# A change to a kernel

A Trainium2 kernel in raw Bass. Each change is traced through the code before it is run; then its result is given, and at the end why.

## The inputs

From the reference program:

~~~python
kernel_name = 'mk_decoder_preln_d2_seqx_r8_70d83c'
~~~

The reference program's inputs, by name, type and shape:

~~~text
x: float32 [8, 56, 128]
ctx_768: float32 [8, 1500, 96]
L0_attn_qkv_w: float32 [384, 128]
L0_attn_qkv_b: float32 [384]
L0_attn_kn_g: float32 [8]
L0_attn_kn_b: float32 [8]
L0_attn_vn_g: float32 [8]
L0_attn_vn_b: float32 [8]
L0_attn_temperature: float32 [16, 1, 1]
L0_attn_attn_bias: float32 [16, 8, 8]
L0_attn_p1_w: float32 [128, 128]
L0_attn_p1_b: float32 [128]
L0_attn_p2_w: float32 [128, 128]
L0_attn_p2_b: float32 [128]
L0_xattn_Wq: float32 [128, 128]
L0_xattn_bq: float32 [128]
L0_xattn_Wk: float32 [96, 128]
L0_xattn_bk: float32 [128]
L0_xattn_Wv: float32 [96, 128]
L0_xattn_bv: float32 [128]
L0_xattn_Wo: float32 [128, 128]
L0_xattn_bo: float32 [128]
L0_ffn_w_gate: float32 [384, 128]
L0_ffn_w_up: float32 [384, 128]
L0_ffn_w_down: float32 [128, 384]
L1_attn_Wp: float32 [128, 256]
L1_attn_bp: float32 [256]
L1_attn_g1: float32 [4, 256]
L1_attn_Whg: float32 [4, 256, 768]
L1_attn_bhg: float32 [4, 768]
L1_attn_Wo: float32 [4, 384, 256]
L1_attn_bo: float32 [4, 256]
L1_attn_g2: float32 [4, 256]
L1_attn_gf: float32 [256]
L1_attn_Wf: float32 [256, 128]
L1_attn_bf: float32 [128]
L1_xattn_g_x: float32 [128]
L1_xattn_b_x: float32 [128]
L1_xattn_g_c: float32 [96]
L1_xattn_b_c: float32 [96]
L1_xattn_Wq: float32 [128, 1024]
L1_xattn_Wk: float32 [96, 1024]
L1_xattn_Wv: float32 [96, 1024]
L1_xattn_Wo: float32 [1024, 128]
L1_ffn_w_gate: float32 [512, 128]
L1_ffn_w_up: float32 [512, 128]
L1_ffn_w_down: float32 [128, 512]
~~~

## The kernel

This version passes the check below. Parts that the changes do not touch are left out, as marked.

~~~python
import math
from contextlib import ExitStack
import concourse.bass as bass
from concourse import mybir
F32 = mybir.dt.float32
F32R = mybir.dt.float32r
BF16 = mybir.dt.bfloat16
I32 = mybir.dt.int32
ALU = mybir.AluOpType
ACT = mybir.ActivationFunctionType
AX = mybir.AxisListType
B, Q, C = 8, 56, 128
N = B * Q
TOK = 112
TT = N // TOK
S, CC = 1500, 96
KT, KP = 12, 125
CA = CC + 1
H = 16
# ... lines 20 to 22 left out
D0, D1 = 8, 64
CLAMP = 10000.0
EPS = 1e-5
MAGIC = 1.5 * 2.0 ** 23
HID, DI = 256, 384
L = 4
I0, I1 = 384, 512
# ... lines 30 to 40 left out
VECTORS = [("L0_attn_qkv_b", 3), ("L0_attn_p1_b", 1), ("L0_attn_p2_b", 1), ("L0_xattn_bq", 1), ("L0_xattn_bo", 1),
# ... lines 42 to 45 left out
ROWS = sum(k for _, k in VECTORS)
# ... lines 47 to 52 left out
def decoder_kernel(nc, p, out):
    with ExitStack() as ctx:
        def sb(name, shape, dt=F32):
            return ctx.enter_context(nc.sbuf_tensor(name, shape, dt))
        made = {}
        def on(name):
            if name not in made:
                made[name] = ctx.enter_context(nc.semaphore(name))
            return made[name]
        ps = ctx.enter_context(nc.psum_tensor("ps", [128, 8 * 512], F32))
        def bank(n, cols=512, at=0):
            return ps[:, 512 * n + at:512 * n + at + cols]
# ... lines 65 to 69 left out
        ones = sb("ones", [128, 128])
        headmask = sb("headmask", [128, H])
# ... lines 72 to 79 left out
        X = sb("X", [128, N])
        Y = sb("Y", [128, N])
        Ypad = sb("Ypad", [128, B, 64])
# ... lines 83 to 85 left out
        T1 = sb("T1", [128, N])
        T2 = sb("T2", [128, N])
        Q0 = sb("Q0", [128, N])
# ... lines 89 to 93 left out
        vrows = sb("vrows", [ROWS, 128])
        vcols = sb("vcols", [128, ROWS])
        def vec(name, k=0, n=1):
            return vcols[:, ROW_OF[name] + k:ROW_OF[name] + k + n]
# ... lines 98 to 100 left out
        kv_brow = sb("kv_brow", [128, 256])
        kv_g8 = sb("kv_g8", [128, 2, 2, 8])
        kv_gb = HH[:, :, :].rearrange("p k n -> p (k n)")[:, 0:512].rearrange("p (m c) -> p m c", m=2)
        temp_col = sb("temp_col", [128, 1])
        ab8 = sb("ab8", [128, 8])
        tempmask = sb("tempmask", [128, 128])
        biasbd = sb("biasbd", [128, 128])
        qkvT = sb("qkvT", [128, 384])
# ... lines 109 to 114 left out
        kv0_w = sb("kv0_w", [CA, 2, 128])
        q0_w = sb("q0_w", [128, 128])
        o0_w = sb("o0_w", [128, 128])
        KG = [sb("KG", [128, H, CA])] * 2
        VO = [sb("VO", [CA, H, 128])] * 2
# ... lines 120 to 127 left out
        VM = turned[:, 0:H * CA].rearrange("p (h c) -> p h c", h=H)
# ... lines 129 to 159 left out
        f0_w = raw[:, 0:1152].rearrange("p (n j k) -> p n j k", n=3, j=12)
        f0_s = sb("f0_s", [128, 2, 36])
        f0T = sb("f0T", [128, 3, 384])
        f1_w = raw[:, 1152:2688].rearrange("p (n c) -> p n c", n=3)
        f1_b = raw[:, 2688:3456].bitcast(BF16).rearrange("p (n c) -> p n c", n=3)
        f1T = sb("f1T", [128, 3, 4, 128], BF16)
        f1_s = sb("f1_s", [128, 3, 3])
# ... lines 167 to 194 left out
        def _(sp):
# ... lines 196 to 199 left out
            for n, w in enumerate(("k", "v")):
                sp.dma_start(kv0_w[0:CC, n, :], p["L0_xattn_W" + w]).then_inc(on("x0_loaded"), 16)
                sp.dma_start(kv0_w[CC:CA, n, :], p["L0_xattn_b" + w].rearrange("(a n) -> a n", a=1)).then_inc(on("x0_loaded"), 16)
            sp.dma_start(q0_w[:, :], p["L0_xattn_Wq"]).then_inc(on("x0_loaded"), 16)
            sp.dma_start(o0_w[:, :], p["L0_xattn_Wo"]).then_inc(on("x0_loaded"), 16)
            load_ctx(sp, 0)
            load_ctx(sp, 1)
            for n, w in enumerate(("up", "gate")):
                sp.dma_start(f0_w[:, n].rearrange("p (t j) k -> p t (j k)", t=3),
                             p["L0_ffn_w_" + w].rearrange("(t p) c -> p t c", p=128)).then_inc(on("f0_loaded"), 16)
            sp.dma_start(f0_w[:, 2].rearrange("p j k -> p (j k)"), p["L0_ffn_w_down"]).then_inc(on("f0_loaded"), 16)
            for n, w in enumerate(("gate", "up")):
                sp.dma_start(f1_w[:, n].rearrange("p (t c) -> p t c", t=4),
                             p["L1_ffn_w_" + w].rearrange("(t p) c -> p t c", p=128)).then_inc(on("f1_loaded"), 16)
            sp.dma_start(f1_w[:, 2], p["L1_ffn_w_down"]).then_inc(on("f1_loaded"), 16)
# ... lines 215 to 228 left out
            sp.wait_ge(on("vo_made"), 2)
# ... lines 230 to 238 left out
        def _(pool):
            step = [0]
            def link(ins):
                step[0] += 1
                ins.then_inc(on("pool_step"), 1)
                pool.wait_ge(on("pool_step"), step[0])
# ... lines 245 to 250 left out
            pool.memset(vrows[:, :], 0.0).then_inc(on("vrows_clear"), 1)
            pool.wait_ge(on("vrows_clear"), 1)
            diagonal(ident[:, :], 1.0)
            link(pool.tensor_scalar(center[:, :], ident[:, :], -1.0 / C, None, ALU.add))
            link(pool.memset(mean128[:, :], 1.0 / C))
            link(pool.memset(col_eps[:, :], EPS))
            link(pool.memset(Ypad[:, :, :], 0.0))
            diagonal(identb[:, :], 1.0)
            diagonal(negident[:, :], -1.0)
            link(pool.memset(headmask[:, :], 1.0))
            link(pool.affine_select(out=headmask[:, :], in_=headmask[:, :], compare_op=ALU.is_ge, fill=0.0, base=0,
                                    pattern=[[-D0, H]], channel_multiplier=1))
            link(pool.affine_select(out=headmask[:, :], in_=headmask[:, :], compare_op=ALU.is_ge, fill=0.0, base=D0 - 1,
                                    pattern=[[D0, H]], channel_multiplier=-1))
            link(pool.memset(ones[:, :], 1.0))
# ... lines 266 to 277 left out
        def _(pe):
            pe.wait_ge(on("const_ready"), 1)
            mm = pe.matmul
            def flip(dst, src, idn=ident):
                k = src.shape[0]
                return pe.transpose(dst, src, idn[0:k, 0:k])
            pe.wait_ge(on("x_loaded"), 16)
# ... lines 285 to 292 stand in the diff
            for t in range(2):
                last = flip(bank(2, 128, 128 * t), p_w[:, t, :])
# ... lines 295 to 306 stand in the diff
                pe.wait_ge(on("ln_squared"), n + 1)
                mm(bank(1, N), mean128[:, :], SQ[:, 0, :], start=True, stop=True).then_inc(on("ln_var"), 1)
# ... lines 309 to 320 stand in the diff
            last.then_inc(on("kvk_made"), 1)
            pe.wait_ge(on("kvm_ready"), 1)
            pe.wait_ge(on("q0_ready"), 1)
            for b in range(B):
                last = mm(bank(1, Q, Q * b), KVM[:, 4 * (b % 2) + b // 2, :], Q0[:, Q * b:Q * b + Q], start=True, stop=True)
            last.then_inc(on("att_made"), 1)
            pe.wait_ge(on("att_ready"), 1)
            mm(bank(2, N), pT[:, 0:128], T1[:, :], start=True, stop=True).then_inc(on("p1_made"), 1)
            pe.wait_ge(on("gelu_ready"), 1)
            mm(bank(3, N), pT[:, 128:256], T2[:, :], start=True, stop=True).then_inc(on("p2_made"), 1)
            def heads_q(l, src):
                for h in range(H):
                    if h >= 4:
                        pe.wait_ge(on("qt_copied%d" % (h % 2)), (l * H + h - 4) // 2 + 1)
                    mm(bank(h % 4, N)[0:CA, :], KG[l][:, h, :], src, start=True, stop=True).then_inc(on("qt_made"), 1)
            def prep(l, b, step, first=False):
                g = l * B + b
                what, r = step
                if what == "turn":
# ... lines 340 to 343 left out
                    if b >= 1:
                        if g >= 2 and r == 0:
                            pe.wait_ge(on("den_inverse"), g - 1)
                        elif g >= 2:
                            pe.wait_ge(on("u_normal"), g - 1)
                    for j in range(4):
                        last = flip(bank((r + 2) % 3 if b else 4 + r, KP, KP * j)[0:CA, :], CX[g % 2][:, 4 * r + j, :])
                    last.then_inc(on("ct_made"), 1)
                if what == "rows":
# ... lines 353 to 358 stand in the diff
                    if r == NR - 1:
                        pe.wait_ge(on("q_size"), g + 1)
                        pe.wait_ge(on("c_size"), g + 1)
                        for n in range(NR):
                            mm(bank(2, 1, EDGE_AT + n), q_size[:, 128 * n:128 * n + 128], c_size[:, 0:1], start=True, stop=True)
                    for j in range(3):
                        last = mm(bank(at + j, 500), QH[g % 2][:, 128 * r:128 * r + 128], CTH[g % 2][:, 500 * j:500 * j + 500], start=True, stop=True)
                    last.then_inc(on("rows_made"), 1)
                if what == "shift":
                    pe.wait_ge(on("max_final"), g + 1)
                    for r in range(NR):
                        last = mm(ps[0:KP, 128 * r:128 * r + 128], MX[g % 2][:, r:r + 1].to_broadcast([128, KP]), negident[:, :], start=True, stop=True)
# ... lines 371 to 374 left out
            def scores(l, b, i):
# ... lines 376 to 385 left out
                mm(dst, ch, qh, start=True, stop=False)
                mm(dst, ch, ql, start=False, stop=False)
                mm(dst, cl, qh, start=False, stop=True).then_inc(on("s_made"), 1)
            def values(l, b, i):
# ... lines 390 to 398 left out
                mm(bank(6 + half, n)[0:CA, :], CX[(l * B + b) % 2][:, kt, :], P[:, g % PB, 0:n],
                   start=(kt == 0), stop=(kt == KT - 1)).then_inc(on("p_used"), 1)
            def finish(l, b, what):
                g = l * B + b
                if what == "den":
                    pe.wait_ge(on("u_copied"), 2 * (g + 1))
                    for r in range(NR):
                        last = mm(bank(2, 1, r), UB[:, 128 * r:128 * r + 128], pick_den[:, :], start=True, stop=True)
                    last.then_inc(on("den_made"), 1)
                if what == "spread":
                    pe.wait_ge(on("den_inverse"), g + 1)
                    for r in range(NR):
# ... lines 411 to 416 stand in the diff
                        pe.wait_ge(on("f0_copied"), 1)
# ... lines 418 to 427 stand in the diff
                    for t in range(4):
                        last = flip(bank(6 + n % 2, 64, 64 * t).bitcast(BF16), f1_b[:, n, 128 * t:128 * t + 128], identb)
                    last.then_inc(on("f1_made"), 1)
            def attend(l):
                for step in list(PREP[l].values())[3:]:
                    if l == 0 and step == ("rows", 2):
                        mlp_weights()
# ... lines 435 to 445 left out
                    values(l, B - 1, i)
                for what in FINISH.values():
                    finish(l, B - 1, what)
            norm(1, X[:, :])
            pe.wait_ge(on("y_ready"), 1)
# ... lines 451 to 457 stand in the diff
            for h in range(H):
                last = mm(bank(2, N), VO[0][:, h, :], QT[:, :, Q * h:Q * h + Q], start=(h == 0), stop=(h == H - 1))
            last.then_inc(on("xo_made"), 1)
            for h in range(H):
                mm(bank(3, B), VO[0][:, h, :], um[:, :], start=(h == 0), stop=(h == H - 1))
            mm(bank(4, B), row_den[:, :], nacc[:, :], start=True, stop=True).then_inc(on("guard_made"), 1)
            def peak(n):
                pe.wait_ge(on("peak_col"), n + 1)
                flip(bank(2, 128)[0:1, :], st[:, 0:1]).then_inc(on("peak_turned"), 1)
                pe.wait_ge(on("peak_one"), n + 1)
                mm(bank(2, 1, 256), ones[0:1, :], st[0:1, 1:2], start=True, stop=True).then_inc(on("peak_made"), 1)
# ... lines 469 to 472 left out
            gained = lambda dst, w: mm(dst, w, DG[:, :], start=True, stop=True)
            norm(2, X[:, :])
            pe.wait_ge(on("x1_loaded"), 64)
            x1_turn(q1_w, 6, "q1_turned", 128, flip)
# ... lines 477 to 483 left out
            for n in range(2):
                for t in range(3):
                    last = mm(bank((5, 6, 7, 3, 4, 0)[3 * n + t], N), f0T[:, n, 128 * t:128 * t + 128], Y[:, :], start=True, stop=True)
# ... lines 487 to 490 left out
            for h in range(H):
                rows = slice(64 * (h % 2), 64 * (h % 2) + 64)
                at = ((3, 4), (0, 7))[h // 8][h % 2]
                last = mm(bank(at, CA, 128 * (h // 2 % 4)), q1T[rows, h // 2, :], k1T[rows, h // 2, :], start=True, stop=True)
# ... lines 495 to 498 left out
            for h in range(H):
                rows = slice(64 * (h % 2), 64 * (h % 2) + 64)
                last = mm(bank(4 + 2 * (h % 2) + h // 8, 128, 128 * (h // 2 % 4))[0:CA, :], v1T[rows, h // 2, :], o1_w[rows, h // 2, :], start=True, stop=True)
            last.then_inc(on("vo_made"), 1)
            peak(4)
            pe.wait_ge(on("fo_ready"), 1)
            for t in range(3):
                last = mm(bank(3, N), f0T[:, 2, 128 * t:128 * t + 128], PM[:, t, :], start=(t == 0), stop=(t == 2))
            last.then_inc(on("fd_made"), 1)
            norm(3, X[:, :])
            pe.wait_ge(on("r_loaded"), 16 * 10)
            pe.wait_ge(on("y_ready"), 2)
            for m in range(2):
                last = mm(bank(2 + m, N), wp[:, 128 * m:128 * m + 128], Y[:, :], start=True, stop=True)
            last.then_inc(on("h_made"), 1)
            def sums(s, n):
                pe.wait_ge(on("rms_squared%d" % s), n + 1)
                for k in range(2):
                    last = mm(bank(6 + s, NH), ones[:, :], SQ[:, k, half_of[s]], start=(k == 0), stop=(k == 1))
                last.then_inc(on("rms_sum%d" % s), 1)
            def gates(s, i, tiles):
                pe.wait_ge(on("hn_ready%d" % s), i + 1)
                for n, m in tiles:
                    for k in range(2):
                        last = mm(bank(3 * s + n // 2, NH, NH * (n % 2)), whg[:, i, k, 128 * m:128 * m + 128], HN[:, k, half_of[s]], start=(k == 0), stop=(k == 1))
                    if n % 2:
                        last.then_inc(on("hg_made%d" % s), 1)
            def gru(s, i):
                pe.wait_ge(on("scan_ready%d" % s), i + 1)
                for m in range(2):
                    for k in range(3):
                        last = mm(bank(3 * s, NH, NH * m), wo[:, i, k, 128 * m:128 * m + 128], ST[s][:, k, :], start=(k == 0), stop=(k == 2))
                last.then_inc(on("gru_made%d" % s), 1)
            tiles = list(enumerate((3, 4, 5, 0, 1, 2)))
# ... lines 533 to 546 left out
            for s in range(2):
                pe.wait_ge(on("hn_ready%d" % s), L + 1)
                for k in range(2):
                    last = mm(bank(3 * s, NH), wf[:, k, :], HN[:, k, half_of[s]], start=(k == 0), stop=(k == 1))
                last.then_inc(on("hf_made"), 1)
            norm(4, X[:, :])
# ... lines 553 to 555 left out
            pe.wait_ge(on("vo_copied"), 2)
            heads_q(1, T1[:, :])
            attend(1)
            pe.wait_ge(on("u_normal"), 2 * B)
            for h in range(H):
                last = mm(bank(2, N), VO[1][:, h, :], QT[:, :, Q * h:Q * h + Q], start=(h == 0), stop=(h == H - 1))
            last.then_inc(on("xo_made"), 1)
            pe.wait_ge(on("ln_in"), 7)
            for t in range(TT):
                last = flip(bank(3, C, C * t)[0:TOK, :], X[:, TOK * t:TOK * t + TOK])
            last.then_inc(on("x1_made"), 1)
            pe.wait_ge(on("f1_copied"), 3)
            for t in range(TT):
                pe.wait_ge(on("xq_quant"), t + 1)
                flip(bank(1, 56).bitcast(BF16), xq1[:, t, :], identb).then_inc(on("xq_turned"), 1)
                pe.wait_ge(on("xq_copied"), t + 1)
                for n in range(2):
                    last = mm(bank(5 + n, I1)[0:TOK, :], xqT[:, t, :], f1T[:, n, :, :], start=True, stop=True)
                last.then_inc(on("gu1_made"), 1)
                pe.wait_ge(on("tq_quant"), t + 1)
                for j in range(4):
                    last = flip(bank(7, 56, 64 * j).bitcast(BF16), tq1[:, 128 * j:128 * j + 128], identb)
                last.then_inc(on("tq_turned"), 1)
                pe.wait_ge(on("tq_copied"), t + 1)
                for j in range(4):
                    last = mm(bank(4, C, 128)[0:TOK, :], tqT[:, j, :], f1T[:, 2, j, :], start=(j == 0), stop=(j == 3))
                last.then_inc(on("d1_made"), 1)
        @block.scalar
# ... lines 584 to 601 stand in the diff
                act.wait_ge(on("ln_centred"), n + 1)
                fn(SQ[:, 0, :], bank(0, N), ACT.Square).then_inc(on("ln_squared"), 1)
                act.wait_ge(on("ln_var"), n + 1)
                fn(LG[:, :], bank(1, N), ACT.Ln, bias=col_eps[:, 0:1]).then_inc(on("ln_log"), 1)
# ... lines 606 to 620 stand in the diff
            def heads_q(l):
                for h in range(1, H, 2):
                    act.wait_ge(on("qt_made"), l * H + h + 1)
                    fn(QT[:, :, Q * h:Q * h + Q], bank(h % 4, N)[0:CA, :].rearrange("p (b q) -> p b q", b=B), ACT.Copy).then_inc(on("qt_copied1"), 1)
            def prep(l, b, step):
                g = l * B + b
                what, r = step
                if what == "turn":
# ... lines 629 to 631 left out
                    fn(CTH[g % 2][:, 500 * r:500 * r + 500], bank((r + 2) % 3 if b else 4 + r, 500)[0:CA, :], ACT.Copy).then_inc(on("ct_high"), 1)
                if what == "rows" and r == 0:
                    if g:
                        act.wait_ge(on("qs_ready"), g)
                    if b == 0:
                        act.wait_ge(on("qt_copied0"), (l + 1) * H // 2)
                        act.wait_ge(on("qt_copied1"), (l + 1) * H // 2)
                    fn(q_size[:, :], QT[:, b, :], ACT.Abs).then_inc(on("q_size"), 1)
                if what == "shift" and l == 0:
                    act.wait_ge(on("shift_made"), g + 1)
                    act.wait_ge(on("qs_ready"), g + 1)
                    fn(LB[g % 2][:, :], ps[0:KP, 0:HQ], ACT.Exp, bias=col_clamp[0:KP, 0:1]).then_inc(on("lb_ready"), 1)
# ... lines 644 to 646 left out
            def square(b):
                act.wait_ge(on("c_centred"), b + 1)
                fn(csq(b), CRAW[b % CB], ACT.Square).then_inc(on("c_square"), 1)
            def root(b):
                act.wait_ge(on("c_var"), b + 1)
                fn(cst[:, 2, :], cst[:, 1, :], ACT.Ln, scale=1.0 / CC, bias=col_eps[0:KP, 0:1]).then_inc(on("c_log"), 1)
                act.wait_ge(on("c_log"), b + 1)
                fn(cst[:, 3, :], cst[:, 2, :], ACT.Exp, scale=-0.5).then_inc(on("c_rstd"), 1)
            def main(l, b, i):
# ... lines 656 to 659 left out
                fn(P[:, g % PB, 0:HALF], bank(3 + g % SB, HALF)[0:KP, :], ACT.Exp, bias=col_top[0:KP, 0:1]).then_inc(on("p_made"), 1)
            def mlp_weights():
                for n in range(3):
                    act.wait_ge(on("f0_made"), n + 1)
                    fn(f0T[:, n, :], bank(6 + n % 2, 384), ACT.Copy).then_inc(on("f0_copied"), 1)
                for n in range(3):
                    act.wait_ge(on("f1_made"), n + 1)
                    fn(f1T[:, n, :, :].rearrange("p t c -> p (t c)"), bank(6 + n % 2, 256).bitcast(BF16), ACT.Copy).then_inc(on("f1_copied"), 1)
            def attend(l):
                for step in list(PREP[l].values())[3:]:
                    if l == 0 and step == ("rows", 2):
                        mlp_weights()
# ... lines 672 to 677 left out
                        if l and 1 <= b < B - 1 and i == ROOT:
                            root(b + 1)
                        if b < B - 1 and i in PREP[l]:
                            prep(l, b + 1, PREP[l][i])
            norm(1)
            act.wait_ge(on("xq_made"), 1)
# ... lines 684 to 689 stand in the diff
            fn(q1T[:, :, :].rearrange("p t c -> p (t c)"), ps[:, 6 * 512:8 * 512], ACT.Copy).then_inc(on("q1_copied"), 1)
            act.wait_ge(on("k1_turned"), 1)
            fn(k1T[:, :, :], ps[:, 4 * 512:6 * 512].rearrange("p (t c) -> p t c", c=128)[:, :, 0:CA], ACT.Copy, scale=D1 ** -0.5).then_inc(on("k1_copied"), 1)
            act.wait_ge(on("v1_turned"), 1)
            fn(v1T[:, :, :], ps[:, 5 * 512:7 * 512].rearrange("p (t c) -> p t c", c=128)[:, :, 0:CA], ACT.Copy).then_inc(on("v1_copied"), 1)
            act.wait_ge(on("gate_quant"), 1)
            fn(PO[:, :, :], PN[:, :, :], ACT.Sigmoid).then_inc(on("gate_sig"), 1)
            act.wait_ge(on("kg1_made"), 1)
            for h in range(4):
                at = (3, 4, 0, 7)[h]
                last = fn(KG[1][:, 8 * (h // 2):8 * (h // 2) + 8, :].rearrange("p (j i) c -> p i j c", i=2)[:, h % 2],
                          bank(at).rearrange("p (j c) -> p j c", c=128)[:, :, 0:CA], ACT.Copy)
            last.then_inc(on("kg1_copied"), 1)
            act.wait_ge(on("vo_made"), 2)
            fn(VO[1][:, :, :].rearrange("p (j i) c -> p i j c", i=2), ps[0:CA, 4 * 512:8 * 512].rearrange("p (i j c) -> p i j c", i=2, c=128), ACT.Copy).then_inc(on("vo_copied"), 1)
            act.preload_act_table_set(EXP_LN_SET)
            norm(3)
            def squares(s, n):
                act.wait_ge(on("rms_in%d" % s), n + 1)
                fn(SQ[:, :, half_of[s]], HH[:, :, half_of[s]], ACT.Square).then_inc(on("rms_squared%d" % s), 1)
            def inverse(s, n):
                act.wait_ge(on("rms_max%d" % s), n + 1)
                fn(LG[:, half_of[s]], T1[:, half_of[s]], ACT.Ln, scale=2.0 ** 20).then_inc(on("rms_log%d" % s), 1)
                act.wait_ge(on("rms_log%d" % s), n + 1)
                fn(RS[:, half_of[s]], LG[:, half_of[s]], ACT.Exp, scale=-0.5, bias=col_rms[:, 0:1]).then_inc(on("rms_inverse%d" % s), 1)
            def gates(s, i):
                for n, m in enumerate((3, 4, 5, 0, 1, 2)):
                    act.wait_ge(on("hg_made%d" % s), 3 * i + n // 2 + 1)
                    src = bank(3 * s + n // 2, NH, NH * (n % 2))
                    bias = vec("L1_attn_bhg", 6 * i + m)
                    if m >= 3:
                        fn(FG[s][:, m - 3, :], src, ACT.Sigmoid, scale=-1.0, bias=r_nbhg[:, i, m - 3:m - 2])
                        fn(ZG[s][:, m - 3, :], src, ACT.Sigmoid, bias=bias)
                    else:
                        fn(ST[s][:, m, :], src, ACT.Sigmoid, bias=bias)
                        last = fn(RL[s][:, m, :], src, ACT.Relu, bias=bias)
# ... lines 726 to 753 left out
            fn(tst[:, 2, :], tst[:, 1, :], ACT.Ln, scale=1.0 / C, bias=col_eps[0:TOK, 0:1]).then_inc(on("t_log"), 1)
            act.wait_ge(on("t_log"), 1)
            fn(tst[:, 3, :], tst[:, 2, :], ACT.Exp, scale=-0.5).then_inc(on("t_rstd"), 1)
            for t in range(TT):
                act.wait_ge(on("xq_turned"), t + 1)
                fn(xqT[:, t, :], bank(1, 56).bitcast(BF16), ACT.Copy).then_inc(on("xq_copied"), 1)
                act.wait_ge(on("gu1_made"), t + 1)
                act.wait_ge(on("gu_scale"), 1)
                fn(g1s[:, :], bank(5, I1)[0:TOK, :], ACT.Sigmoid, scale=tst[:, 6, t:t + 1]).then_inc(on("g1_sig"), 1)
                act.wait_ge(on("tq_turned"), t + 1)
                fn(tqT[:, :, :], ps[:, 7 * 512:7 * 512 + 256].bitcast(BF16).rearrange("p (j c) -> p j c", j=4)[:, :, 0:TOK], ACT.Copy).then_inc(on("tq_copied"), 1)
        @block.vector
        def _(dve):
            tt, ts, stt, red = dve.tensor_tensor, dve.tensor_scalar, dve.scalar_tensor_tensor, dve.tensor_reduce
            step = [0]
            def link(ins):
                step[0] += 1
                ins.then_inc(on("dve_step"), 1)
                dve.wait_ge(on("dve_step"), step[0])
            def norm(n, dst):
                dve.wait_ge(on("ln_rstd"), n + 1)
                return tt(dst, bank(0, N), RS[:, :], ALU.mult)
# ... lines 776 to 791 stand in the diff
            dve.wait_ge(on("a_rows"), 16 * 7)
            for m in range(2):
                dve.tensor_copy(kv_gb[:, m, :].rearrange("p (n h d) -> p n h d", n=2, h=H),
                                kv_g8[:, m].unsqueeze(2).to_broadcast([128, 2, H, D0]))
            blocks = headmask[:, :].unsqueeze(2).to_broadcast([128, H, D0])
            ts(tempmask[:, :].rearrange("p (h e) -> p h e", h=H), blocks, temp_col[:, 0:1], 1.0 / Q, ALU.mult, ALU.mult)
            link(tt(biasbd[:, :].rearrange("p (h e) -> p h e", h=H), blocks, ab8[:, :].unsqueeze(1).to_broadcast([128, H, D0]), ALU.mult))
            dve.wait_ge(on("kv_made"), 1)
            link(tt(KV[:, :, :], ps[:, 1024:2048].rearrange("p (t c) -> p t c", t=4), kv_brow[:, :].unsqueeze(1).to_broadcast([128, 4, 256]), ALU.add))
            groups = KV[:, :, :].rearrange("p t (g d) -> p (t g) d", d=D0)
            groups2 = KV2[:, :, :].rearrange("p t (g d) -> p (t g) d", d=D0)
            link(red(gs[:, :], groups, AX.X, ALU.add))
            link(ts(gs[:, :], gs[:, :], 1.0 / D0, None, ALU.mult))
# ... lines 805 to 826 stand in the diff
                    dve.wait_ge(on("qt_copied0"), (l + 1) * H // 2)
                    dve.wait_ge(on("qt_copied1"), (l + 1) * H // 2)
                if g >= 2:
                    dve.wait_ge(on("s_made"), HALVES * (g - 1))
                link(dve.tensor_copy(QH[g % 2][:, :], QT[:, b, :]))
                tt(QL[g % 2][:, :], QT[:, b, :], QH[g % 2][:, :].bitcast(F32), ALU.subtract).then_inc(on("q_split"), 1)
            def prep(l, b, step, first=False):
                g = l * B + b
                what, r = step
                if what == "turn":
                    dve.wait_ge(on("ct_high"), 3 * g + r + 1)
                    at = slice(500 * r, 500 * r + 500)
                    tt(CTL[g % 2][:, at], bank((r + 2) % 3 if b else 4 + r, 500)[0:CA, :], CTH[g % 2][:, at].bitcast(F32), ALU.subtract).then_inc(on("ct_split"), 1)
                if what == "rows":
                    dve.wait_ge(on("rows_made"), NR * g + r + 1)
                    at = 1536 * (r % 2) if first else 0
                    red(MX[g % 2][:, r:r + 1], ps[:, at:at + 1536].rearrange("p (j c) -> p j c", j=3)[:, :, 0:500], AX.XY, ALU.max).then_inc(on("max_ready"), 1)
                    if r == 1 and b or r == 0 and not b:
                        red(c_size[:, 0:1], CTH[g % 2][:, :].bitcast(F32), AX.X, ALU.max, apply_absolute_value=True).then_inc(on("c_size"), 1)
                    if r == NR - 1:
                        dve.wait_ge(on("max_ready"), NR * (g + 1))
                        link(stt(MX[g % 2][:, :], bank(2, NR, EDGE_AT), EDGE, MX[g % 2][:, :], ALU.mult, ALU.add))
                        bound = CLAMP if l == 0 else 3.0e38
                        ts(MX[g % 2][:, :], MX[g % 2][:, :], bound, -bound, ALU.min, ALU.max).then_inc(on("max_final"), 1)
                if what == "shift":
                    dve.wait_ge(on("shift_made"), g + 1)
                    row = slice(CC, CA)
                    link(tt(shifted[row, :], ps[row, 0:HQ], QT[row, b, :], ALU.add))
                    link(dve.tensor_copy(QH[g % 2][row, :], shifted[row, :]))
                    tt(QL[g % 2][row, :], shifted[row, :], QH[g % 2][row, :].bitcast(F32), ALU.subtract).then_inc(on("qs_ready"), 1)
# ... lines 857 to 859 left out
            def main(l, b, i):
                g = (l * B + b) * HALVES + i
                if l == 0:
# ... lines 863 to 865 left out
                    stt(P[:, g % PB, 0:HALF], P[:, g % PB, 0:HALF], TOP_EXP, LB[b % 2][:, HALF * (i % 2):HALF * (i % 2) + HALF], ALU.min, ALU.max).then_inc(on("p_clipped"), 1)
            def finish(l, b, what):
# ... lines 868 to 877 left out
                if what == "den":
                    dve.wait_ge(on("den_made"), g + 1)
                    dve.reciprocal(DN[:, :], bank(2, NR)).then_inc(on("den_inverse"), 1)
                if what == "spread":
                    dve.wait_ge(on("spread_made"), g + 1)
                    stt(QT[:, b, :], UB[:, :], 1.0, ps[0:CA, 0:HQ], ALU.mult, ALU.mult, accum_out=nacc[:, b:b + 1]).then_inc(on("u_normal"), 1)
            def c_centre(b):
                cx = CRAW[b % CB]
                dve.wait_ge(on("c_loaded%d" % (b % CB)), 16 * (b // CB + 1))
                link(red(cst[:, 1, :], cx, AX.X, ALU.add))
                link(ts(cst[:, 0, :], cst[:, 1, :], 1.0 / CC, None, ALU.mult))
                tt(cx, cx, cst[:, 0, :].unsqueeze(2).to_broadcast([KP, KT, CC]), ALU.subtract).then_inc(on("c_centred"), 1)
            def c_squares(b):
                dve.wait_ge(on("c_square"), b + 1)
                red(cst[:, 1, :], csq(b), AX.X, ALU.add).then_inc(on("c_var"), 1)
            def c_scale(b):
# ... lines 894 to 923 stand in the diff
                    for i in range(HALVES):
                        main(l, b, i)
                        if b < B - 1 and i == SPLIT_Q:
                            split_q(l, b + 1)
                        if b and i == LAG - 1:
# ... lines 929 to 935 left out
                        if l and 1 <= b < B - 1 and i == SQUARES:
                            c_squares(b + 1)
                        if b < B - 1 and i in PREP[l]:
                            prep(l, b + 1, PREP[l][i])
                for what in ("copy", *FINISH.values()):
# ... lines 941 to 946 stand in the diff
            attend(0)
            dve.wait_ge(on("um_sum"), B)
            ts(um[:, :], um[:, :], 1.0 / S, None, ALU.mult).then_inc(on("um_ready"), 1)
            dve.wait_ge(on("xo_made"), 1)
            link(ts(T1[:, :], bank(2, N), vec("L0_xattn_bo"), None, ALU.add))
            dve.wait_ge(on("guard_made"), 1)
            link(ts(alt[:, :], bank(3, B), vec("L0_xattn_bo"), None, ALU.add))
            link(red(nsum[:, :], bank(4, B), AX.X, ALU.add))
            link(dve.tensor_copy(T2[:, :].rearrange("p (b q) -> p b q", b=B), alt[:, :].unsqueeze(2).to_broadcast([128, B, Q])))
            link(tt(nmask[:, :], nsum[:, :], nsum[:, :], ALU.not_equal))
            link(dve.copy_predicated(T1[:, :], nmask[:, 0:1].to_broadcast([128, N]), T2[:, :]))
            tt(X[:, :], X[:, :], T1[:, :], ALU.add).then_inc(on("ln_in"), 1)
            def quant(n, t, dst=None):
                dst = t if dst is None else dst
                red(st[:, 0:1], t, AX.XY if len(t.shape) == 3 else AX.X, ALU.max, apply_absolute_value=True).then_inc(on("peak_col"), 1)
                dve.wait_ge(on("peak_turned"), n + 1)
                red(st[0:1, 1:2], bank(2, 128)[0:1, :], AX.X, ALU.max).then_inc(on("peak_one"), 1)
                dve.wait_ge(on("peak_made"), n + 1)
                link(ts(st[:, 2:3], bank(2, 1, 256), 1.0 / 32767.0, 1e-12, ALU.mult, ALU.max))
                link(dve.reciprocal(st[:, 3:4], st[:, 2:3]))
                link(ts(dst, t, st[:, 3:4], MAGIC, ALU.mult, ALU.add))
                link(ts(dst, dst, MAGIC + 32767.0, MAGIC - 32768.0, ALU.min, ALU.max))
                return ts(dst, dst, MAGIC, st[:, 2:3], ALU.subtract, ALU.mult)
# ... lines 970 to 972 left out
            link(dve.tensor_copy(PM[:, :, :], ps[:, 5 * 512:8 * 512].rearrange("p (t c) -> p t c", t=3)[:, :, 0:N]))
            link(quant(1, PM[:, :, :]))
            dve.wait_ge(on("ug_made"), 2)
            for t, k in enumerate((3, 4, 0)):
# ... lines 977 to 981 left out
            link(ts(PO[:, :, :], PO[:, :, :], 65536.0, MAGIC, ALU.mult, ALU.add))
            link(ts(PO[:, :, :], PO[:, :, :], MAGIC + 65535.0, MAGIC, ALU.min, ALU.max))
            link(ts(PO[:, :, :], PO[:, :, :], MAGIC, 1.0 / 65536.0, ALU.subtract, ALU.mult))
            link(tt(PN[:, :, :], PN[:, :, :], PO[:, :, :], ALU.mult))
            link(quant(3, PN[:, :, :]))
            link(tt(PM[:, :, :], PN[:, :, :], PM[:, :, :], ALU.mult))
            quant(4, PM[:, :, :]).then_inc(on("fo_ready"), 1)
            dve.wait_ge(on("fd_made"), 1)
            tt(X[:, :], X[:, :], bank(3, N), ALU.add).then_inc(on("ln_in"), 1)
            for name, k in (("L1_attn_g1", 2 * L), ("L1_attn_g2", 2 * L), ("L1_attn_gf", 2)):
                ts(vec(name, 0, k), vec(name, 0, k), 1.0, HID ** 0.5, ALU.add, ALU.mult)
            gates = vec("L1_attn_bhg", 0, 6 * L).rearrange("p (l t) -> p l t", l=L)[:, :, 3:6]
# ... lines 994 to 996 left out
            for s in range(2):
                for m in range(2):
                    last = ts(HH[:, m, half_of[s]], bank(2 + m, NH, NH * s), vec("L1_attn_bp", m), None, ALU.add)
                last.then_inc(on("rms_in%d" % s), 1)
            def floor(s, n):
                dve.wait_ge(on("rms_sum%d" % s), n + 1)
                ts(T1[:, half_of[s]], bank(6 + s, NH), 1e-24, None, ALU.max).then_inc(on("rms_max%d" % s), 1)
            def scaled(s, n, gain, k0):
                dve.wait_ge(on("rms_inverse%d" % s), n + 1)
                dve.wait_ge(on("rms_in%d" % s), n + 1)
                for k in range(2):
                    last = stt(HN[:, k, half_of[s]], HH[:, k, half_of[s]], vec(gain, k0 + k), RS[:, half_of[s]], ALU.mult, ALU.mult)
                return last
            def values(s, i):
                dve.wait_ge(on("gates_ready%d" % s), i + 1)
                z, g = ZG[s], ST[s]
                link(stt(g, g, 0.5, RL[s], ALU.min, ALU.add))
                link(tt(z, z, g, ALU.mult))
            def scan(s):
                f, z, g = FG[s], ZG[s], ST[s]
                firsts = [t.rearrange("p m (b q) -> p (m b) q", q=Q)[:, :, 0:1] for t in (f, z)]
                link(tt(firsts[1], firsts[1], firsts[0], ALU.add))
                link(ts(firsts[0], firsts[0], 0.0, None, ALU.mult))
                flat = [t.rearrange("p m n -> p (m n)") for t in (f, z, g)]
                dve.tensor_tensor_scan(flat[2], flat[0], flat[1], 0.0, ALU.mult, ALU.add).then_inc(on("scan_ready%d" % s), 1)
            def add_gru(s, i):
                dve.wait_ge(on("gru_made%d" % s), i + 1)
                for m in range(2):
                    last = stt(HH[:, m, half_of[s]], bank(3 * s, NH, NH * m), vec("L1_attn_bo", 2 * i + m), HH[:, m, half_of[s]], ALU.add, ALU.add)
                last.then_inc(on("rms_in%d" % s), 1)
            def add_norm(s, i):
                link(scaled(s, 2 * i + 1, "L1_attn_g2", 2 * i))
                tt(HH[:, :, half_of[s]], HH[:, :, half_of[s]], HN[:, :, half_of[s]], ALU.add).then_inc(on("rms_in%d" % s), 1)
# ... lines 1030 to 1063 left out
            ts(T1[:, :], T1[:, :], vec("L1_xattn_g_x"), vec("L1_xattn_b_x"), ALU.mult, ALU.add).then_inc(on("yx_ready"), 1)
# ... lines 1065 to 1068 left out
            tt(X[:, :], X[:, :], bank(2, N), ALU.add).then_inc(on("ln_in"), 1)
# ... lines 1070 to 1076 left out
            red(tst[:, 1, :], yo[:, :, :], AX.X, ALU.add).then_inc(on("t_var"), 1)
# ... lines 1078 to 1082 left out
            ts(tst[:, 6, :], tst[:, 4, :], f1_s[0:TOK, 1, 0:1], None, ALU.mult).then_inc(on("gu_scale"), 1)
# ... lines 1084 to 1086 left out
            for t in range(TT):
                ts(xq1[:, t, :], xn1[:, t, :], MAGIC - 128.0, MAGIC, ALU.max, ALU.subtract).then_inc(on("xq_quant"), 1)
            for t in range(TT):
# ... lines 1090 to 1099 left out
                ts(tq1[:, :], up, MAGIC, None, ALU.subtract).then_inc(on("tq_quant"), 1)
                dve.wait_ge(on("d1_made"), t + 1)
                stt(yo[:, t, :], bank(4, C, 128)[0:TOK, :], st[0:TOK, 7:8], xt1[:, t, :], ALU.mult, ALU.add).then_inc(on("y_out"), 1)
# ... lines 1103 to 1117 left out
~~~

## The check

Each version is built for the chip and then run in the instruction-level simulator with its race detector on. The run must end, and the outputs must be finite and agree with the reference within bounds. A version can fail by a data race, a semaphore race, a deadlock, NaN or inf, wrong values, a read of memory that it has not written, or a refusal by the build. The simulator fills memory that was never written with NaN and refuses most reads of bytes that still belong to an earlier tile.

## Change 1, to the kernel above

~~~diff
--- before.py
+++ after.py
@@ -285,8 +285,6 @@
             for t in range(TT):
                 last = flip(bank(0, TOK, TOK * t), xtok[:, t, :])
             last.then_inc(on("x_turned"), 1)
-            pe.wait_ge(on("vectors"), 16 * len(VECTORS))
-            flip(bank(4, ROWS), vrows[:, :]).then_inc(on("vectors_turned"), 1)
             pe.wait_ge(on("a_loaded"), 48)
             for t in range(3):
                 flip(bank(1, 128, 128 * t), qkv_w[:, t, :])
@@ -295,12 +293,8 @@
             last.then_inc(on("a_turned"), 1)
             pe.wait_ge(on("x0_loaded"), 96)
             for n in range(2):
-                last = flip(bank(3, CA, 128 * n), kv0_w[:, n, :])
+                last = flip(bank(7, CA, 128 * n), kv0_w[:, n, :])
             last.then_inc(on("kv0_turned"), 1)
-            pe.wait_ge(on("vm_ready"), 1)
-            for h in range(H):
-                last = mm(bank(4 + h // 4, 128, 128 * (h % 4))[0:CA, :], VM[:, h, :], o0_w[:, :], start=True, stop=True)
-            last.then_inc(on("vo_made"), 1)
             def norm(n, src):
                 pe.wait_ge(on("ln_in"), n + 1)
                 mm(bank(0, N), center[:, :], src, start=True, stop=True).then_inc(on("ln_centred"), 1)
@@ -309,12 +303,13 @@
             norm(0, X[:, :])
             pe.wait_ge(on("a_copied"), 2)
             pe.wait_ge(on("ypad_ready"), 1)
-            mm(bank(1, N), qkvT[:, 0:128], Ypad[:, :, 0:Q], start=True, stop=True).then_inc(on("q0_made"), 1)
             for t in range(4):
                 last = mm(bank(2, 256, 256 * t), Ypad[:, 2 * t:2 * t + 2, :], qkvT[:, 128:384], start=True, stop=True)
             last.then_inc(on("kv_made"), 1)
+            mm(bank(1, N), qkvT[:, 0:128], Ypad[:, :, 0:Q], start=True, stop=True).then_inc(on("q0_made"), 1)
+            pe.wait_ge(on("vectors"), 16 * len(VECTORS))
+            flip(bank(0, ROWS), vrows[:, :]).then_inc(on("vectors_turned"), 1)
             pe.wait_ge(on("kv_normal"), 1)
-            pe.wait_ge(on("vo_copied"), 1)
             for b in range(B):
                 r = slice(64 * (b % 2), 64 * (b % 2) + Q)
                 last = mm(bank(4 + b % 2, 128, 128 * (b // 2)), KV[r, b // 2, 0:128], KV[r, b // 2, 128:256], start=True, stop=True)
@@ -353,6 +348,8 @@
                     pe.wait_ge(on("ct_split"), 3 * (g + 1))
                     pe.wait_ge(on("q_split"), g + 1)
                     ahead = 2 if first else 1
+                    if g == 0 and r == 1:
+                        pe.wait_ge(on("vo_copied"), 1)
                     if r >= ahead:
                         pe.wait_ge(on("max_ready"), NR * g + r - ahead + 1)
                     at = 3 * (r % 2) if first else 0
@@ -411,6 +408,7 @@
                         last = mm(ps[0:CA, 128 * r:128 * r + 128], DN[:, r:r + 1].to_broadcast([128, CA]), ident[:, :], start=True, stop=True)
                     last.then_inc(on("spread_made"), 1)
             def mlp_weights():
+                pe.wait_ge(on("vo_copied"), 1)
                 pe.wait_ge(on("f0_quant"), 1)
                 for n in range(3):
                     if n == 2:
@@ -418,10 +416,8 @@
                     for t in range(3):
                         last = flip(bank(6 + n % 2, 128, 128 * t), f0_w[:, n, 4 * t:4 * t + 4, :].rearrange("p j k -> p (j k)"))
                     last.then_inc(on("f0_made"), 1)
-                pe.wait_ge(on("f1_abs"), 1)
+                pe.wait_ge(on("f1_quant"), 1)
                 pe.wait_ge(on("f0_copied"), 3)
-                mm(bank(6, 3), ones[:, :], f1_s[:, 0, :], start=True, stop=True).then_inc(on("f1_mean"), 1)
-                pe.wait_ge(on("f1_quant"), 1)
                 for n in range(3):
                     if n == 2:
                         pe.wait_ge(on("f1_copied"), 1)
@@ -451,7 +447,16 @@
             mm(bank(2, N), q0_w[:, :], Y[:, :], start=True, stop=True).then_inc(on("xq_made"), 1)
             pe.wait_ge(on("xq_ready"), 1)
             first_turns(0)
+            pe.wait_ge(on("f1_abs"), 1)
+            pe.wait_ge(on("kg0_ready"), 1)
+            mm(bank(7, 3), ones[:, :], f1_s[:, 0, :], start=True, stop=True).then_inc(on("f1_mean"), 1)
             heads_q(0, Q0[:, :])
+            pe.wait_ge(on("ct_split"), 3)
+            pe.wait_ge(on("vm_ready"), 1)
+            pe.wait_ge(on("f1_mean_read"), 1)
+            for h in range(H):
+                last = mm(bank(4 + h // 4, 128, 128 * (h % 4))[0:CA, :], VM[:, h, :], o0_w[:, :], start=True, stop=True)
+            last.then_inc(on("vo_made"), 1)
             attend(0)
             pe.wait_ge(on("u_normal"), B)
             pe.wait_ge(on("um_ready"), 1)
@@ -584,18 +589,18 @@
         def _(act):
             fn = act.activation
             one = lambda ap: ap.rearrange("(a n) -> a n", a=1)
+            act.dma_start(kv_brow[:, :], p["L0_attn_qkv_b"][128:384].partition_broadcast(128)).then_inc(on("a_rows"), 16)
+            for n, w in enumerate(("kn", "vn")):
+                for m, k in enumerate("gb"):
+                    act.dma_start(kv_g8[:, m, n, :], p["L0_attn_%s_%s" % (w, k)].partition_broadcast(128)).then_inc(on("a_rows"), 16)
+            act.dma_start(temp_col[:, :], p["L0_attn_temperature"].rearrange("h a b -> h (a b)").unsqueeze(1).to_broadcast([H, D0, 1])).then_inc(on("a_rows"), 16)
+            act.dma_start(ab8[:, :], p["L0_attn_attn_bias"].rearrange("h d e -> (h d) e")).then_inc(on("a_rows"), 16)
             act.wait_ge(on("vrows_clear"), 1)
             for name, k in VECTORS:
                 v = p[name]
                 w = v.shape[-1] if v.shape[-1] < 128 else 128
                 flat = v.rearrange("l (t p) -> (l t) p", p=w) if len(v.shape) == 2 else v.rearrange("(t p) -> t p", p=w)
                 act.dma_start(vrows[ROW_OF[name]:ROW_OF[name] + k, 0:w], flat).then_inc(on("vectors"), 16)
-            act.dma_start(kv_brow[:, :], p["L0_attn_qkv_b"][128:384].partition_broadcast(128)).then_inc(on("a_rows"), 16)
-            for n, w in enumerate(("kn", "vn")):
-                for m, k in enumerate("gb"):
-                    act.dma_start(kv_g8[:, m, n, :], p["L0_attn_%s_%s" % (w, k)].partition_broadcast(128)).then_inc(on("a_rows"), 16)
-            act.dma_start(temp_col[:, :], p["L0_attn_temperature"].rearrange("h a b -> h (a b)").unsqueeze(1).to_broadcast([H, D0, 1])).then_inc(on("a_rows"), 16)
-            act.dma_start(ab8[:, :], p["L0_attn_attn_bias"].rearrange("h d e -> (h d) e")).then_inc(on("a_rows"), 16)
             act.preload_act_table_set(EXP_LN_SET)
             act.wait_ge(on("const_ready"), 1)
             def norm(n):
@@ -606,15 +611,13 @@
                 act.wait_ge(on("ln_log"), n + 1)
                 fn(RS[:, :], LG[:, :], ACT.Exp, scale=-0.5).then_inc(on("ln_rstd"), 1)
             norm(0)
-            act.wait_ge(on("vo_made"), 1)
-            fn(VO[0][:, :, :].rearrange("p h c -> p (h c)"), ps[0:CA, 4 * 512:8 * 512], ACT.Copy).then_inc(on("vo_copied"), 1)
-            act.wait_ge(on("q0_made"), 1)
-            act.wait_ge(on("vcols_ready"), 1)
-            fn(Q0[:, :], bank(1, N), ACT.Identity, bias=vec("L0_attn_qkv_b")).then_inc(on("q0_ready"), 1)
             act.wait_ge(on("kv_var"), 1)
             fn(gs[:, :], gv[:, :], ACT.Ln, scale=1.0 / D0, bias=col_eps[:, 0:1]).then_inc(on("kv_log"), 1)
             act.wait_ge(on("kv_log"), 1)
             fn(gv[:, :], gs[:, :], ACT.Exp, scale=-0.5).then_inc(on("kv_rstd"), 1)
+            act.wait_ge(on("q0_made"), 1)
+            act.wait_ge(on("vcols_ready"), 1)
+            fn(Q0[:, :], bank(1, N), ACT.Identity, bias=vec("L0_attn_qkv_b")).then_inc(on("q0_ready"), 1)
             act.wait_ge(on("p1_made"), 1)
             fn(T2[:, :], bank(2, N), ACT.Gelu, bias=vec("L0_attn_p1_b")).then_inc(on("gelu_ready"), 1)
             act.preload_act_table_set(EXP_LN_SET)
@@ -684,6 +687,8 @@
             fn(Q0[:, :], bank(2, N), ACT.Identity, bias=vec("L0_xattn_bq")).then_inc(on("xq_ready"), 1)
             first_turns(0)
             heads_q(0)
+            act.wait_ge(on("vo_made"), 1)
+            fn(VO[0][:, :, :].rearrange("p h c -> p (h c)"), ps[0:CA, 4 * 512:8 * 512], ACT.Copy).then_inc(on("vo_copied"), 1)
             attend(0)
             norm(2)
             act.wait_ge(on("q1_turned"), 1)
@@ -776,16 +781,9 @@
             dve.wait_ge(on("const_ready"), 1)
             dve.wait_ge(on("x_turned"), 1)
             dve.tensor_copy(X[:, :], bank(0, N)).then_inc(on("ln_in"), 1)
-            dve.wait_ge(on("vectors_turned"), 1)
-            dve.tensor_copy(vcols[:, :], bank(4, ROWS)).then_inc(on("vcols_ready"), 1)
             dve.wait_ge(on("a_turned"), 1)
             dve.tensor_copy(qkvT[:, :], bank(1, 384)).then_inc(on("a_copied"), 1)
             dve.tensor_copy(pT[:, :], bank(2, 256)).then_inc(on("a_copied"), 1)
-            dve.wait_ge(on("kv0_turned"), 1)
-            mask = headmask[:, :].unsqueeze(2).to_broadcast([128, H, CA])
-            link(tt(VM[:, :, :], bank(3, CA, 128).unsqueeze(1).to_broadcast([128, H, CA]), mask, ALU.mult))
-            ts(T1[:, 0:1], headmask[:, 0:1], 1.0, None, ALU.mult).then_inc(on("vm_ready"), 1)
-            stt(KG[0][:, :, :], bank(3, CA, 0).unsqueeze(1).to_broadcast([128, H, CA]), D0 ** -0.5, mask, ALU.mult, ALU.mult).then_inc(on("kg0_ready"), 1)
             norm(0, Y[:, :]).then_inc(on("y0_ready"), 1)
             dve.wait_ge(on("y0_ready"), 1)
             dve.tensor_copy(Ypad[:, :, 0:Q], Y[:, :].rearrange("p (b q) -> p b q", b=B)).then_inc(on("ypad_ready"), 1)
@@ -805,22 +803,50 @@
             link(tt(groups, groups, gs[:, :].unsqueeze(2).to_broadcast([128, 128, D0]), ALU.subtract))
             link(tt(groups2, groups, groups, ALU.mult))
             red(gv[:, :], groups2, AX.X, ALU.add).then_inc(on("kv_var"), 1)
+            dve.wait_ge(on("vectors_turned"), 1)
+            dve.tensor_copy(vcols[:, :], bank(0, ROWS)).then_inc(on("vcols_ready"), 1)
             dve.wait_ge(on("kv_rstd"), 1)
             link(tt(groups, groups, gv[:, :].unsqueeze(2).to_broadcast([128, 128, D0]), ALU.mult))
             link(tt(KV[:, :, :], KV[:, :, :], kv_gb[:, 0, :].unsqueeze(1).to_broadcast([128, 4, 256]), ALU.mult))
             tt(KV[:, :, :], KV[:, :, :], kv_gb[:, 1, :].unsqueeze(1).to_broadcast([128, 4, 256]), ALU.add).then_inc(on("kv_normal"), 1)
+            dve.wait_ge(on("kv0_turned"), 1)
+            mask = headmask[:, :].unsqueeze(2).to_broadcast([128, H, CA])
+            tt(VM[:, :, :], bank(7, CA, 128).unsqueeze(1).to_broadcast([128, H, CA]), mask, ALU.mult).then_inc(on("vm_ready"), 1)
             dve.wait_ge(on("kvk_made"), 1)
             link(tt(KVM[:, :, :], ps[:, 2048:3072].rearrange("p (b c) -> p b c", b=B), tempmask[:, :].unsqueeze(1).to_broadcast([128, B, 128]), ALU.mult))
             tt(KVM[:, :, :], KVM[:, :, :], biasbd[:, :].unsqueeze(1).to_broadcast([128, B, 128]), ALU.add).then_inc(on("kvm_ready"), 1)
+            stt(KG[0][:, :, :], bank(7, CA, 0).unsqueeze(1).to_broadcast([128, H, CA]), D0 ** -0.5, mask, ALU.mult, ALU.mult).then_inc(on("kg0_ready"), 1)
+            dve.wait_ge(on("f1_loaded"), 48)
+            red(f1_s[:, 0, :], f1_w[:, :, :], AX.X, ALU.add, apply_absolute_value=True).then_inc(on("f1_abs"), 1)
             dve.wait_ge(on("att_made"), 1)
             tt(T1[:, :], bank(1, N), Y[:, :], ALU.add).then_inc(on("att_ready"), 1)
+            dve.wait_ge(on("f0_loaded"), 48)
+            fw = f0_w[:, :, :, :].rearrange("p n j k -> p (n j) k")
+            link(red(f0_s[:, 0, :], fw, AX.X, ALU.max, apply_absolute_value=True))
+            link(ts(f0_s[:, 0, :], f0_s[:, 0, :], 1.0 / 7.0, 1e-12, ALU.mult, ALU.max))
+            link(dve.reciprocal(f0_s[:, 1, :], f0_s[:, 0, :]))
+            link(tt(fw, fw, f0_s[:, 1, :].unsqueeze(2).to_broadcast([128, 36, 32]), ALU.mult))
             dve.wait_ge(on("p2_made"), 1)
             link(stt(T1[:, :], bank(3, N), vec("L0_attn_p2_b"), Y[:, :], ALU.add, ALU.add))
             tt(X[:, :], X[:, :], T1[:, :], ALU.add).then_inc(on("ln_in"), 1)
+            def f1_step(n):
+                if n == 0:
+                    dve.wait_ge(on("f1_mean"), 1)
+                    ts(f1_s[:, 1, :], bank(7, 3), 1.0 / (I1 * C), 1e-5, ALU.mult, ALU.max).then_inc(on("f1_mean_read"), 1)
+                    dve.wait_ge(on("f1_mean_read"), 1)
+                    link(dve.reciprocal(f1_s[:, 2, :], f1_s[:, 1, :]))
+                elif n <= 3:
+                    link(ts(f1_w[:, n - 1, :], f1_w[:, n - 1, :], f1_s[:, 2, n - 1:n], MAGIC, ALU.mult, ALU.add))
+                elif n == 4:
+                    link(ts(f1_w[:, :, :], f1_w[:, :, :], MAGIC + 1.0, MAGIC - 1.0, ALU.min, ALU.max))
+                elif n == 5:
+                    ts(f1_b[:, :, :], f1_w[:, :, :], MAGIC, None, ALU.subtract).then_inc(on("f1_quant"), 1)
             def heads_q(l):
                 for h in range(0, H, 2):
                     dve.wait_ge(on("qt_made"), l * H + h + 1)
                     dve.tensor_copy(QT[:, :, Q * h:Q * h + Q], bank(h % 4, N)[0:CA, :].rearrange("p (b q) -> p b q", b=B)).then_inc(on("qt_copied0"), 1)
+                    if l == 0:
+                        f1_step(h // 2)
             def split_q(l, b):
                 g = l * B + b
                 if b == 0:
@@ -894,30 +920,8 @@
                 dve.wait_ge(on("c_rstd"), b + 1)
                 dve.wait_ge(on("p_used"), HALVES * (B + b - 1))
                 tt(CX[b % 2][:, :, 0:CC], CRAW[b % CB], cst[:, 3, :].unsqueeze(2).to_broadcast([KP, KT, CC]), ALU.mult).then_inc(on("c_normal"), 1)
-            def mlp_weights():
-                dve.wait_ge(on("f0_loaded"), 48)
-                fw = f0_w[:, :, :, :].rearrange("p n j k -> p (n j) k")
-                link(red(f0_s[:, 0, :], fw, AX.X, ALU.max, apply_absolute_value=True))
-                link(ts(f0_s[:, 0, :], f0_s[:, 0, :], 1.0 / 7.0, 1e-12, ALU.mult, ALU.max))
-                link(dve.reciprocal(f0_s[:, 1, :], f0_s[:, 0, :]))
-                link(tt(fw, fw, f0_s[:, 1, :].unsqueeze(2).to_broadcast([128, 36, 32]), ALU.mult))
-                link(ts(fw, fw, MAGIC, MAGIC, ALU.add, ALU.subtract))
-                link(ts(fw, fw, 7.0, -8.0, ALU.min, ALU.max))
-                tt(fw, fw, f0_s[:, 0, :].unsqueeze(2).to_broadcast([128, 36, 32]), ALU.mult).then_inc(on("f0_quant"), 1)
-                dve.wait_ge(on("f1_loaded"), 48)
-                red(f1_s[:, 0, :], f1_w[:, :, :], AX.X, ALU.add, apply_absolute_value=True).then_inc(on("f1_abs"), 1)
-                dve.wait_ge(on("f1_mean"), 1)
-                link(ts(f1_s[:, 1, :], bank(6, 3), 1.0 / (I1 * C), 1e-5, ALU.mult, ALU.max))
-                link(dve.reciprocal(f1_s[:, 2, :], f1_s[:, 1, :]))
-                for n in range(3):
-                    last = ts(f1_w[:, n, :], f1_w[:, n, :], f1_s[:, 2, n:n + 1], MAGIC, ALU.mult, ALU.add)
-                link(last)
-                link(ts(f1_w[:, :, :], f1_w[:, :, :], MAGIC + 1.0, MAGIC - 1.0, ALU.min, ALU.max))
-                ts(f1_b[:, :, :], f1_w[:, :, :], MAGIC, None, ALU.subtract).then_inc(on("f1_quant"), 1)
             def attend(l):
                 split_q(l, 0)
-                if l == 0:
-                    mlp_weights()
                 for step in list(PREP[l].values())[3:]:
                     prep(l, 0, step, True)
                 for b in range(B):
@@ -941,6 +945,9 @@
                     finish(l, B - 1, what)
             ts(DG[:, 0:CC], ident[0:CC, 0:CC], vec("L1_xattn_g_c")[0:CC, :], None, ALU.mult).then_inc(on("dg_ready"), 1)
             dve.tensor_copy(DG[:, CC:CA], vec("L1_xattn_b_c")[0:CC, :]).then_inc(on("dg_ready"), 1)
+            link(ts(fw, fw, MAGIC, MAGIC, ALU.add, ALU.subtract))
+            link(ts(fw, fw, 7.0, -8.0, ALU.min, ALU.max))
+            tt(fw, fw, f0_s[:, 0, :].unsqueeze(2).to_broadcast([128, 36, 32]), ALU.mult).then_inc(on("f0_quant"), 1)
             norm(1, Y[:, :]).then_inc(on("y_ready"), 1)
             first_turns(0)
             heads_q(0)
~~~

### Trace

1. Hunks in order.
- PE: the `vrows` flip leaves bank 4. The `kv0_w` flips go to bank 7 instead of 3. The 16 VO matmuls (banks 4-7) leave the prologue.
- PE: `kv_made` now precedes `q0_made`. The `vrows` flip goes to bank 0 after them. `wait vo_copied` before the kvk matmuls goes.
- PE `prep` rows: a `vo_copied` wait at g=0, r=1. PE `mlp_weights`: a `vo_copied` wait, and the mean matmul removed.
- PE before and after `heads_q(0)`: `f1_mean` into bank 7, then VO into banks 4-7.
- ACT: the `a_rows` DMAs go first. The VO copy moves after `heads_q(0)`. Q0 moves after the kv Ln/Exp pair.
- DVE: the `vcols`, `VM` and `KG[0]` writes move later. `mlp_weights` is split into the f1 abs sum, two f0 parts and `f1_step`.

2. ACT DMAs. The seven `a_rows` DMAs (1+4+1+1) write `kv_brow`, `kv_g8`, `temp_col` and `ab8`. None touches `vrows`, so going ahead of `vrows_clear` is sound. DVE still waits `16 * 7`, the full total. `vectors` is waited at `16 * len(VECTORS)`, also the full total, so no partial count is trusted.

3. Does the flip into bank 0 overwrite live data? Bank 0 held the centred X, read by ACT `Square` and by DVE `norm(0, Y)`. PE waited `ypad_ready`, which DVE raises after waiting `y0_ready`; `ln_var` came after `ln_squared`. Both readers are done. The DVE copy out of bank 0 carries `vcols_ready`. The next bank 0 write is `norm(1)`, behind `ln_in` 2, raised by DVE after several completed links that follow the copy. Closed.

4. `vcols` readers. ACT reads it for Q0 after `vcols_ready`, and later for the Gelu bias. DVE reads `L0_attn_p2_b` after the copy. The Trainium skill (VectorE page) warns that the pipeline drain does not make a same-engine read-after-write safe and that one intervening op or a semaphore does. Here many linked operations, such as the one following `kv_rstd`, stand between them. Closed.

5. Bank 1: `q0_made` overwrites qkv transposes (copied, `a_copied` 2) and the variance (its Ln precedes `ypad_ready`). Attention writes bank 1 only after `q0_ready`. Banks 2-3 take `kv_made`: pT was copied from bank 2 under `a_copied` 2, and bank 3 is no longer used by kv0. The p1 and p2 writes to banks 2 and 3 follow the DVE read of `ps[:, 1024:2048]` through `kv_var` and `kv_normal`. Closed.

6. Prologue deadlock walk. PE: x, a, kv0, norm 0, `kv_made`, `q0_made`, vectors flip, then waits `kv_normal`. DVE: `kv_made`, `kv_var`, `vectors_turned`, `kv_rstd`, `kv_normal`. ACT: norm 0, `kv_var`, Ln, Exp gives `kv_rstd`, then `q0_made` and `vcols_ready`, Q0. ACT no longer waits for VO here, and Q0 is behind nothing that needs Q0. DVE next: `kv0_turned` (raised already), VM, `kvk_made` (PE needs `kv_normal`, raised), KVM, `KG[0]`, `f1_loaded`. PE: `kvm_ready`, `q0_ready`, attention. No cycle. The SP loads for f0 and f1 are issued after `load_ctx(sp, 0)` and `load_ctx(sp, 1)`; the body of `load_ctx` is left out.

7. Bank 7 between the kv0 flips and its readers: kvk uses banks 4-5; p1 and p2 use 2-3; `first_turns(0)` uses `4 + r`, banks 4-6. DVE reads bank 7 twice, for VM and for `KG[0]`. PE's `f1_mean` write waits `kg0_ready`; the VM read is earlier on DVE, with a linked KVM op waited between, and ACT/DVE are strict FIFO per the Trainium skill's TensorE page. Both reads are finished. Closed by `pe.wait_ge(on("kg0_ready"), 1)`.

8. VM lives in `turned[:, 0:H * CA]` and now stays live from the kv stage until after `first_turns(0)`. Does another tensor in `turned` get written meanwhile? Other views of `turned` are in lines left out. Printed writes in that span include KVM, KG, T1, X, Y, CTH, CTL, QT, Q0 and the f0/f1 views of `raw`; none is shown to be in `turned`. This stays the residual doubt and no printed line makes it a fault.

9. f1 mean. `f1_abs` follows `f1_loaded` 48 (three DMAs of 16). `ones` [128,128] and `f1_s[:, 0, :]` [128,3] make bank 7 columns 0-2, legal. DVE's read raises `f1_mean_read`, then DVE waits it before the reciprocal, which is linked.

10. `f1_step` by hand, h=0,2,...,14, so n=0..7. n=0: mean and reciprocal. n=1,2,3: `f1_w[:, 0]`, `[:, 1]`, `[:, 2]` with scalars `f1_s[:, 2, 0:1]` to `2:3`. n=4: clamp of all three. n=5: `f1_b`, raising `f1_quant`. n=6,7: nothing. Every f1_w step is linked. The same arithmetic as before, in the same order; all three parts run.

11. `heads_q(0)` cycle? PE issues `f1_mean` before the first head, so DVE's `f1_mean` wait at n=0 is met. For that PE needs `f1_abs` and `kg0_ready`, raised before DVE's attention wait. PE head 4 waits `qt_copied0` 1, raised before `f1_step(0)`. Odd heads are ACT's, which waits only on `qt_made`. No cycle.

12. VO matmuls. PE waits `ct_split` 3, so banks 4-6 are read by ACT (`ct_high` precedes each split) and by DVE. It waits `f1_mean_read` for bank 7 and `vm_ready` for the operand. h=0 writes bank 4 columns 0-127, h=5 bank 5 column 128, h=15 bank 7 column 384. Each is a complete group with start and stop. A start clears the bank's written bits, but no other group is open, and the data stays. ACT waits `vo_made` 1, reads banks 4-7, and raises `vo_copied` 1.

13. Attend against that copy. With `first`, r=0 writes banks 0-2 while ACT reads 4-7: disjoint. Its q_split wait covers the QT copies out of banks 0-3. r=1 writes banks 3-5 and now waits `vo_copied` 1. `mlp_weights`, entered before r=2, uses banks 6-7 and waits `vo_copied` too. ACT reaches the copy before `attend(0)`, needing nothing from rows. The later scores follow that `vo_copied` wait on PE. Final use of `VO[0]` follows the same wait. Is there a bank collision between ACT and DVE? DVE reads bank 7 only before `f1_mean_read`, banks 0 and 2 in heads, and banks 0-2 in r=0's reduction. Closed.

14. `mlp_weights` on PE: `f0_quant` comes from DVE before `norm(1, Y)`; `f1_quant` from `f1_step(5)`. Bank 6 at f0 n=2 waits `f0_copied` 1; f1 n=0 waits `f0_copied` 3. The removed `f1_mean` in bank 6 had its only reader moved along with it. ACT's mlp copies are unchanged.

15. f0 chain on DVE: max, scale, reciprocal and multiply are linked before `p2_made`; round and clamp are linked after DG, and the rescale raises `f0_quant`. `f0_s[:, 0]` is untouched between. `fw` and `mask` are names of the same function, defined before use. The removed T1 dummy write had `vm_ready` as its only purpose, now carried by the VM write itself.

16. Weighing: every moved producer keeps a wait ahead of its consumer, and no cycle appears. The riskiest new access is the r=1 row matmul into banks 3-5 while ACT may still read VO from 4-7; the `vo_copied` wait at `g == 0 and r == 1` closes it. The longer life of VM in `turned` is the only doubt that the printed lines cannot settle. The forecast is a pass.

Verdict before the run: it passes the check (chance of passing: 86 in 100).

### Result

The version failed with a data race.

~~~text
PsumBankConflict: PSUM bank conflict (core 0): PE WRITE(ps) and the earlier DVE READ(ps) both use PSUM bank 1, partitions 0-31, and nothing orders them: the earlier instruction is DVE instruction #2 and engine PE is only synchronized with DVE instructions through #1.
Prior Instruction I-6370 : DVE TensorCopy wait:S[a_turned]>=1 out=[dt.float32@qkvT_set:[[384, 128], [1, 384]]] in=[dt.float32@ps_set+512:[[4096, 128], [1, 384]]]  update:S[a_copied]++1
Current Instruction I-194 :  PE Matmult wait:S[ln_squared]>=1 out=[dt.float32@ps_set+512:[[4096, 128], [1, 448]]] in=[dt.float32@SQ_set:[[896, 128], [1, 448]], dt.float32@mean128_set:[[128, 128], [1, 128]]] start_tensor_calc=True stop_tensor_calc=True tile_size=(128, 128) tile_position=(0, 0)  update:S[ln_var]++1
~~~

## Trying a fix

The message pairs PE's `ln_var` matmul, `mean128` times `SQ` into 448 columns of bank 1, with DVE instruction #2, the 384-column `qkvT` copy out of bank 1. PE knows DVE only through #1, the `X` copy that raised `ln_in`. Neither `ln_in` nor ACT's `ln_squared` says that #2 has finished. Before the change, PE waited `vm_ready` ahead of `norm(0, X[:, :])`, and DVE raised it after both `a_copied` copies. Moving the VO block took that wait away; step 5 checked `a_copied` only for `q0_made`, after the first bank 1 overwrite. A repair can order the `qkvT` copy before `ln_var`. Moving the existing `a_copied` wait ahead of `norm(0, X[:, :])` does so without touching the shared `norm` and still protects bank 2 and `qkvT`.

~~~diff
--- before.py
+++ after.py
@@ -301,6 +301,6 @@
                 pe.wait_ge(on("ln_squared"), n + 1)
                 mm(bank(1, N), mean128[:, :], SQ[:, 0, :], start=True, stop=True).then_inc(on("ln_var"), 1)
+            pe.wait_ge(on("a_copied"), 2)
             norm(0, X[:, :])
-            pe.wait_ge(on("a_copied"), 2)
             pe.wait_ge(on("ypad_ready"), 1)
             for t in range(4):
~~~

With `a_copied` at 2 before `norm(0, X[:, :])`, DVE's copies out of banks 1 and 2 are complete before `ln_var` writes. DVE raises both counts after `a_turned`, which PE has already raised, and before waiting for `ln_rstd`, so no cycle arises. No semaphore total changes. The remaining risk is a second fault that this one hid, chiefly the longer life of `VM` in `turned`, whose other views are left out. A pass is likely. Chance of passing: 82 in 100.

The patched version passed the check.

The pass confirms that ordering the copies before `norm(0, X[:, :])` cures the race; the patched version was not run on a chip. It orders more than the race needs: the `ln_centred` matmul, which writes bank 0, and the bank 1 write both wait for the `pT` copy too, though bank 1 needs only the `qkvT` copy. "checked `a_copied` only for `q0_made`" is false: step 5 also used it for `pT` in bank 2.

## Why change 1 failed

The deciding rule is the Trainium skill's PSUM page: two engines must not access one bank and quadrant at the same time, so semaphores, directly or through a chain, have to order them. In the passing kernel `pe.wait_ge(on("vm_ready"), 1)` gave that order, though it was written for the VO operand. The chip does not arbitrate: an overlap raises `PSUM_COLLISION` and can corrupt the read, and a late copy would read variances as weights. A chip is therefore exposed; whether the timing overlaps there was not run.

The trace in hindsight. Step 5 went wrong. For bank 1 it closed the case with "overwrites qkv transposes (copied, `a_copied` 2)", although the write it tested was not the first one after the transposes. Step 3 visited the same norm for bank 0 only.

Step 1 listed the VO matmuls as leaving but not the `vm_ready` wait that left with them, and step 12 followed that wait only as protection for the VO operand. Its second role was never tested. Listing what PE waits on from DVE before the first `ln_var` matmul in the changed version would have given only `ln_in` 1, one copy short.

Step 16's "every moved producer keeps a wait ahead of its consumer" looks at the moved data and says nothing of the old bank 1 reader.

To carry over. When a block is moved out from in front of other work on one engine, list which other-engine instructions its waits had covered, and check what the remaining work reads and writes, including inside helper calls, against the conflicting accesses that only those waits ordered. In PSUM any two engines on one bank and quadrant conflict, reads against reads included.
